# A change to a kernel

A Trainium2 kernel in Tile for eight cores. Each change is traced through the code before it is run; then its result is given, and at the end why.

## The inputs

From the reference program:

~~~python
kernel_name = 'mk_xattn_ffn_d1_seqx_r4_e438a9'
~~~

The reference program's inputs, by name, type and shape, before any split over the cores:

~~~text
x: bfloat16 [8, 512, 256]
ctx_1024: bfloat16 [8, 512, 256]
L0_xattn_Wq: bfloat16 [256, 256]
L0_xattn_bq: bfloat16 [256]
L0_xattn_Wk: bfloat16 [256, 256]
L0_xattn_bk: bfloat16 [256]
L0_xattn_Wv: bfloat16 [256, 256]
L0_xattn_bv: bfloat16 [256]
L0_xattn_gamma: bfloat16 [256]
L0_xattn_beta: bfloat16 [256]
L0_ffn_gate_w: bfloat16 [8, 256]
L0_ffn_expert_w: bfloat16 [8, 256, 256]
~~~

## The kernel

This version passes the check below.

~~~python
from concourse import mybir
BF = mybir.dt.bfloat16
F32 = mybir.dt.float32
I32 = mybir.dt.int32
U32 = mybir.dt.uint32
ALU = mybir.AluOpType
AF = mybir.ActivationFunctionType
def input_shard_spec():
    sp = (("core_a", "core_b", "hbm"), None, None)
    return {"x": sp, "ctx_1024": sp}
def kernel(tc, ins, outs):
    nc = tc.nc
    with (
        tc.sbuf_pool(name="const", bufs=1) as cp,
        tc.sbuf_pool(name="work", bufs=2) as wp,
        tc.sbuf_pool(name="ptile", bufs=8) as pp,
        tc.psum_pool(name="spsum", bufs=2) as sp,
        tc.psum_pool(name="apsum", bufs=1) as ap_,
        tc.psum_pool(name="xpsum", bufs=1) as xp,
        tc.psum_pool(name="mpsum", bufs=2) as mp,
        tc.manual_schedule(),
    ):
        _body(tc, nc, ins, outs[0], cp, wp, pp, sp, ap_, xp, mp)
def _body(tc, nc, ins, out, cp, wp, pp, sp, ap_, xp, mp):
    x, ctx = ins["x"], ins["ctx_1024"]
    x_sb = cp.tile([128, 4, 256], BF, name="x_sb")
    ctxT = cp.tile([128, 2, 512], BF, name="ctxT")
    wkT = cp.tile([128, 2, 256], BF, name="wkT")
    wqT = cp.tile([128, 2, 256], BF, name="wqT")
    wvT = cp.tile([128, 2, 256], BF, name="wvT")
    weT = cp.tile([128, 2, 2048], BF, name="weT")
    rows = cp.tile([1, 3, 256], BF, name="rows")
    gb = cp.tile([128, 2, 256], BF, name="gb")
    gw = cp.tile([8, 256], BF, name="gw")
    xr = x[0].rearrange("(c p) f -> p c f", p=128)
    nc.sync.dma_start(out=x_sb[:, 0, :], in_=xr[:, 0, :])
    nc.scalar.dma_start(out=x_sb[:, 1, :], in_=xr[:, 1, :])
    nc.sync.dma_start_transpose(out=ctxT[:], in_=ctx[0])
    nc.sync.dma_start_transpose(out=wkT[:], in_=ins["L0_xattn_Wk"][:, :])
    nc.sync.dma_start_transpose(out=wqT[:], in_=ins["L0_xattn_Wq"][:, :])
    nc.sync.dma_start_transpose(out=wvT[:], in_=ins["L0_xattn_Wv"][:, :])
    nc.sync.dma_start_transpose(out=weT[:], in_=ins["L0_ffn_expert_w"][:, :, :].rearrange("e f h -> (e f) h"))
    onesm = cp.tile([128, 512], BF, name="onesm")
    ident = cp.tile([128, 128], BF, name="ident")
    negI = cp.tile([128, 128], BF, name="negI")
    iota8 = cp.tile([128, 8], F32, name="iota8")
    iotai = cp.tile([128, 9], I32, name="iotai")
    pbit = cp.tile([128, 1], I32, name="pbit")
    mask = cp.tile([128, 2], F32, name="mask")
    V = cp.tile([128, 4, 16, 32], BF, name="V")
    xb = cp.tile([128, 4, 256], BF, name="xb")
    st1 = cp.tile([128, 4, 6], F32, name="st1")
    mv1 = cp.tile([128, 4, 2], F32, name="mv1")
    rs1 = cp.tile([128, 4], F32, name="rs1")
    xn = cp.tile([128, 4, 256], BF, name="xn")
    KT = cp.tile([128, 2, 512], BF, name="KT")
    QT = cp.tile([128, 2, 2, 512], BF, name="QT")
    xnT = cp.tile([128, 2, 512], BF, name="xnT")
    gT = cp.tile([128, 2, 8], BF, name="gT")
    warm = cp.tile([1, 1], F32, name="warm")
    mhalf = cp.tile([128, 4], F32, name="mhalf")
    nc.vector.memset(onesm[:], 1.0)
    nc.vector.memset(mhalf[:], -0.5)
    nc.scalar.activation(out=warm[:], in_=onesm[0:1, 0:1], func=AF.Exp)
    nc.gpsimd.iota(iotai[:, 8:9], [[0, 1]], base=0, channel_multiplier=1)
    nc.gpsimd.dma_start(out=rows[:, 0, :], in_=ins["L0_xattn_bk"][:].unsqueeze(0))
    nc.gpsimd.affine_select(out=ident[:], in_=onesm[:, 0:128], compare_op=ALU.is_equal, fill=0.0, base=0, pattern=[[-1, 128]], channel_multiplier=1)
    nc.gpsimd.dma_start(out=rows[:, 1, :], in_=ins["L0_xattn_bq"][:].unsqueeze(0))
    nc.gpsimd.dma_start(out=x_sb[:, 2:4, :], in_=xr[:, 2:4, :])
    nc.vector.tensor_scalar(out=pbit[:], in0=iotai[:, 8:9], scalar1=16, scalar2=None, op0=ALU.bitwise_and)
    nc.vector.memset(V[:].rearrange("p a b c -> p (a b c)").bitcast(U32), 0)
    nc.vector.tensor_scalar(out=mask[:, 1:2], in0=pbit[:], scalar1=1.0 / 16.0, scalar2=None, op0=ALU.mult)
    nc.vector.tensor_scalar(out=mask[:, 0:1], in0=pbit[:], scalar1=-1.0 / 16.0, scalar2=1.0, op0=ALU.mult, op1=ALU.add)
    def rstd(dst, var):
        nc.vector.tensor_scalar_add(dst, var, 1e-5)
        nc.gpsimd.tensor_tensor(out=dst, in0=dst, in1=mhalf[:, 0 : dst.shape[1]], op=ALU.pow)
    def ln1a(cs):
        for c in cs:
            nc.vector.bn_stats(st1[:, c, :], x_sb[:, c, :])
        for c in cs:
            nc.vector.bn_aggr(mv1[:, c, :], st1[:, c, :])
        lo, hi = cs[0], cs[-1] + 1
        rstd(rs1[:, lo:hi], mv1[:, lo:hi, 1])
    def ln1b(c):
        nc.vector.tensor_scalar(out=xn[:, c, :], in0=x_sb[:, c, :], scalar1=mv1[:, c, 0:1], scalar2=rs1[:, c : c + 1], op0=ALU.subtract, op1=ALU.mult)
    def dummy(k, n=512):
        ps = sp.tile([128, 1024], F32, name="S")
        for _ in range(k):
            nc.tensor.matmul(ps[:, 0:n], lhsT=onesm[:, 0:128], rhs=onesm[:, 0:n], start=True, stop=True, skip_group_check=True)
    def gates():
        gps = mp.tile([128, 512], F32, name="m")
        for b in range(2):
            nc.tensor.matmul(gps[:, b * 8 : b * 8 + 8], lhsT=gw[:, b * 128 : (b + 1) * 128], rhs=ident[0:8, 0:8], start=True, stop=True, skip_group_check=True)
        nc.vector.tensor_copy(gT[:], gps[:, 0:16].rearrange("p (b e) -> p b e", b=2))
    def proj_bias(ps, i, b, n):
        nc.tensor.matmul(ps[:, 0:n], lhsT=rows[:, i, b * 128 : (b + 1) * 128], rhs=onesm[0:1, 0:n], start=True, stop=False)
    def kproj(ps, b, k0, kn, eng):
        for kb in range(2):
            nc.tensor.matmul(ps[:, 0:kn], lhsT=wkT[:, kb, b * 128 : (b + 1) * 128], rhs=ctxT[:, kb, k0 : k0 + kn], start=False, stop=kb == 1)
        if eng == "act":
            nc.scalar.activation(out=KT[:, b, k0 : k0 + kn], in_=ps[:, 0:kn], func=AF.Copy)
        else:
            nc.vector.tensor_copy(KT[:, b, k0 : k0 + kn], ps[:, 0:kn])
    def xtr(cs):
        n = len(cs) * 128
        ps = xp.tile([128, 2, 256], BF, name="x")
        for i, c in enumerate(cs):
            for kb in range(2):
                nc.tensor.transpose(ps[:, kb, i * 128 : (i + 1) * 128], xn[:, c, kb * 128 : (kb + 1) * 128], ident[:])
        nc.vector.tensor_copy(xnT[:, :, cs[0] * 128 : (cs[-1] + 1) * 128], ps[:, :, 0:n])
    def qproj(ps, b, q0, qn, eng="dve"):
        for kb in range(2):
            nc.tensor.matmul(ps[:, 0:qn], lhsT=wqT[:, kb, b * 128 : (b + 1) * 128], rhs=xnT[:, kb, q0 : q0 + qn], start=False, stop=kb == 1)
        for par in range(2):
            if eng == "both" and par == 0:
                nc.scalar.activation(out=QT[:, b, par, q0 : q0 + qn], in_=ps[:, 0:qn], func=AF.Copy, scale=mask[:, par : par + 1])
            else:
                nc.vector.tensor_scalar(out=QT[:, b, par, q0 : q0 + qn], in0=ps[:, 0:qn], scalar1=mask[:, par : par + 1], scalar2=None, op0=ALU.mult)
    def vproj(kc):
        ps = mp.tile([128, 512], F32, name="m")
        for kb in range(2):
            nc.tensor.matmul(ps[:, 0:256], lhsT=ctxT[:, kb, kc * 128 : (kc + 1) * 128], rhs=wvT[:, kb, :], start=kb == 0, stop=False)
        nc.tensor.matmul(ps[:, 0:256], lhsT=onesm[0:1, 0:128], rhs=rows[:, 2, :], start=False, stop=True)
        nc.vector.tensor_copy(V[:, kc, :, 0:16], ps[:, 0:256].rearrange("p (h d) -> p h d", h=16))
    tiles = [(0, (2 * kp, 2 * kp + 1), qq) for qq in range(4) for kp in range(2)]
    tiles += [(c, (kc,), qh) for c in range(1, 4) for qh in range(2) for kc in range(4)]
    def rhs_cols(t, src):
        c, kcs, qq = t
        if c == 0:
            return src[:, qq * 128 : (qq + 1) * 128]
        return src.rearrange("p (r q) -> p q r", q=16)[:, 8 * qq : 8 * qq + 8, :]
    def qk(t):
        c, kcs, qq = t
        b = c // 2
        S = sp.tile([128, 1024], F32, name="S")
        w = 512 // len(kcs) // 2
        for kk, kc in enumerate(kcs):
            for par in range(2):
                for gi in range(2):
                    g = 2 * (c % 2) + gi
                    o = gi * 512 + (kk * 2 + par) * w
                    dst = S[:, o : o + w]
                    if c:
                        dst = dst.rearrange("p (q r) -> p q r", r=32)
                    nc.tensor.matmul(
                        dst,
                        lhsT=KT[32 * g : 32 * g + 32, b, kc * 128 : (kc + 1) * 128],
                        rhs=rhs_cols(t, QT[32 * g : 32 * g + 32, b, par, :]),
                        start=True, stop=True, skip_group_check=True,
                        tile_position=(32 * g, 0),
                    )
        return S
    def ex(S):
        P = pp.tile([128, 1024], BF, name="P")
        nc.scalar.activation(out=P[:], in_=S[:], func=AF.Exp)
        return P
    def pv(acc, P, t):
        c, kcs, qq = t
        w = 512 // len(kcs) // 2
        for kk, kc in enumerate(kcs):
            for hl in range(4):
                gi, par = hl // 2, hl % 2
                o = gi * 512 + (kk * 2 + par) * w
                nc.tensor.matmul(acc[32 * hl : 32 * hl + 32, qq * w : (qq + 1) * w], lhsT=V[:, kc, 4 * c + hl, :], rhs=P[:, o : o + w], start=kc == 0, stop=kc == 3, tile_position=(0, 32 * hl), skip_group_check=True)
    ctxs = {}
    def zpart(c, acc, h):
        if c not in ctxs:
            ctxs[c] = dict(
                zt=wp.tile([128, 16, 32], F32, name="zt"),
                rec=wp.tile([128, 16], F32, name="rec"),
                y=wp.tile([128, 256], BF, name="y"),
                s1=wp.tile([128, 12], F32, name="s1"),
            )
        d = ctxs[c]
        zt, rec, y, s1 = d["zt"], d["rec"], d["y"], d["s1"]
        q = slice(8 * h, 8 * h + 8)
        f = slice(128 * h, 128 * h + 128)
        if c == 0:
            if h == 0:
                nc.vector.transpose(zt[:], acc[:].rearrange("p (r q) -> p q r", q=16))
        else:
            nc.vector.transpose(zt[:, q, :], acc[:, 256 * h : 256 * h + 256].rearrange("p (q r) -> p q r", r=32))
        nc.vector.reciprocal(rec[:, q], zt[:, q, 16])
        eng = nc.vector if c == 3 else nc.gpsimd
        eng.tensor_tensor(out=zt[:, q, 0:16], in0=zt[:, q, 0:16], in1=rec[:, q].unsqueeze(2).to_broadcast([128, 8, 16]), op=ALU.mult)
        eng.tensor_tensor(out=y[:, f].rearrange("p (q d) -> p q d", d=16), in0=zt[:, q, 0:16], in1=xn[:, c, f].rearrange("p (q d) -> p q d", d=16), op=ALU.add)
    def post(c):
        last = c == 3
        d = ctxs[c]
        y, s1 = d["y"], d["s1"]
        m1 = wp.tile([128, 2], F32, name="m1")
        r1 = wp.tile([128, 1], F32, name="r1")
        for h in range(2):
            nc.vector.bn_stats(s1[:, 6 * h : 6 * h + 6], y[:, 128 * h : 128 * h + 128])
        nc.vector.bn_aggr(m1[:], s1[:])
        rstd(r1[:], m1[:, 1:2])
        t = wp.tile([128, 256], F32, name="t")
        nc.vector.scalar_tensor_tensor(out=t[:], in0=y[:], scalar=m1[:, 0:1], in1=gb[:, 0, :], op0=ALU.subtract, op1=ALU.mult)
        yield
        x2 = wp.tile([128, 256], BF, name="x2")
        sm = wp.tile([128, 1], BF, name="sm")
        with nc.allow_low_precision(reason="row sum feeds a bf16 matmul operand"):
            nc.vector.scalar_tensor_tensor(out=x2[:], in0=t[:], scalar=r1[:], in1=xb[:, c, :], op0=ALU.mult, op1=ALU.add, accum_out=sm[:])
        ps = mp.tile([128, 512], F32, name="m")
        for kb in range(2):
            sl = ps[:, kb * 128 : (kb + 1) * 128]
            nc.tensor.matmul(sl, lhsT=x2[:, kb * 128 : (kb + 1) * 128], rhs=ident[:], start=True, stop=False, skip_group_check=True)
            nc.tensor.matmul(sl, lhsT=sm[:].to_broadcast([128, 128]), rhs=negI[:], start=False, stop=True, skip_group_check=True)
        if not last:
            yield
        x2T = wp.tile([128, 2, 128], BF, name="x2T")
        nc.vector.tensor_copy(x2T[:], ps[:, 0:256].rearrange("p (k q) -> p k q", k=2))
        gps = mp.tile([128, 512], F32, name="m")
        for kb in range(2):
            nc.tensor.matmul(gps[:, 0:8], lhsT=x2T[:, kb, :], rhs=gT[:, kb, :], start=kb == 0, stop=kb == 1)
        s2 = wp.tile([128, 6], F32, name="s2")
        m2 = wp.tile([128, 2], F32, name="m2")
        r2 = wp.tile([128, 1], F32, name="r2")
        nc.vector.bn_stats(s2[:], x2[:])
        nc.vector.bn_aggr(m2[:], s2[:])
        rstd(r2[:], m2[:, 1:2])
        if not last:
            yield
        sc = wp.tile([128, 8], F32, name="sc")
        mx = wp.tile([128, 8], F32, name="mx")
        ix = wp.tile([128, 8], U32, name="ix")
        oh = wp.tile([128, 8], F32, name="oh")
        nc.vector.tensor_copy(sc[:], gps[:, 0:8])
        nc.vector.max(mx[:], sc[:])
        nc.vector.max_index(ix[:], mx[:], sc[:])
        nc.vector.tensor_scalar(out=oh[:], in0=iota8[:], scalar1=ix[:, 0:1], scalar2=None, op0=ALU.is_equal)
        sel = xp.tile([128, 512], F32, name="x")
        nc.tensor.matmul(sel[:, 0:256], lhsT=ident[:], rhs=x2[:], start=True, stop=False)
        accq = []
        def accumulate(stop):
            tmp = accq.pop(0)
            for i in range(2):
                nc.tensor.matmul(sel[:, 0:256], lhsT=ident[:], rhs=tmp[:, i, :], start=False, stop=stop and i == 1)
        for n in range(4):
            if last:
                big = sp.tile([128, 1024], F32, name="S") if n % 2 == 0 else big
                eps_ = big[:, (n % 2) * 512 : (n % 2) * 512 + 512]
            else:
                eps_ = mp.tile([128, 512], F32, name="m")[:]
            for kb in range(2):
                nc.tensor.matmul(eps_, lhsT=x2T[:, kb, :], rhs=weT[:, kb, n * 512 : (n + 1) * 512], start=kb == 0, stop=kb == 1)
            tmp = wp.tile([128, 2, 256], BF, name="tmp%d" % n)
            if last and n % 2 == 1:
                for i in range(2):
                    e = 2 * n + i
                    nc.scalar.activation(out=tmp[:, i, :], in_=eps_[:, i * 256 : (i + 1) * 256], func=AF.Copy, scale=oh[:, e : e + 1])
            else:
                nc.vector.tensor_tensor(out=tmp[:], in0=eps_.rearrange("p (e f) -> p e f", e=2), in1=oh[:, 2 * n : 2 * n + 2].unsqueeze(2).to_broadcast([128, 2, 256]), op=ALU.mult)
            accq.append(tmp)
            if not last:
                if n > 0:
                    accumulate(False)
                yield
        while accq:
            accumulate(len(accq) == 1)
        mr = wp.tile([128, 1], F32, name="mr")
        xq = wp.tile([128, 256], BF, name="xq")
        nc.vector.tensor_tensor(out=mr[:], in0=m2[:, 0:1], in1=r2[:], op=ALU.mult)
        nc.vector.tensor_scalar(out=xq[:], in0=x2[:], scalar1=mr[:], scalar2=None, op0=ALU.subtract)
        if not last:
            yield
        o = wp.tile([128, 256], BF, name="o")
        nc.vector.scalar_tensor_tensor(out=o[:], in0=sel[:, 0:256], scalar=r2[:], in1=xq[:], op0=ALU.mult, op1=ALU.add)
        every = wp.tile([128, 8, 256], BF, name="every")
        with tc.collective(replica_groups=[list(range(8))], shared_outs=[every[:]], sems=1) as cc:
            (recv,) = cc.sems
            cc.remote_dma_broadcast_einops(every[:], o[:], remote_sem=recv, repeat="R p f -> S p R f")
            cc.wait_inc(recv, 16, acquire=[every[:]])
        nc.sync.dma_start(out=out[:, c * 128 : (c + 1) * 128, :].rearrange("r p f -> p r f"), in_=every[:])
    dummy(7)
    ln1a([0])
    kps = mp.tile([128, 512], F32, name="m")
    proj_bias(kps, 0, 0, 256)
    qps = mp.tile([128, 512], F32, name="m")
    proj_bias(qps, 1, 0, 128)
    ln1a([1])
    ln1b(0)
    xtr([0])
    ln1b(1)
    kproj(kps, 0, 0, 256, "act")
    qproj(qps, 0, 0, 128, "both")
    kps = mp.tile([128, 512], F32, name="m")
    proj_bias(kps, 0, 0, 256)
    kproj(kps, 0, 256, 256, "dve")
    S = [qk(tiles[0])]
    nc.gpsimd.dma_start(out=rows[:, 2, :], in_=ins["L0_xattn_bv"][:].unsqueeze(0))
    xtr([1])
    S.append(qk(tiles[1]))
    ln1a([2, 3])
    qps = mp.tile([128, 512], F32, name="m")
    proj_bias(qps, 1, 0, 128)
    qproj(qps, 0, 128, 128)
    nc.gpsimd.dma_start(out=gb[:, 0, :], in_=ins["L0_xattn_gamma"][:].unsqueeze(0).to_broadcast([128, 256]))
    nc.gpsimd.dma_start(out=gb[:, 1, :], in_=ins["L0_xattn_beta"][:].unsqueeze(0).to_broadcast([128, 256]))
    nc.gpsimd.dma_start(out=gw[:], in_=ins["L0_ffn_gate_w"][:, :])
    nc.gpsimd.iota(iotai[:, 0:8], [[1, 8]], base=0, channel_multiplier=0)
    def early():
        ln1b(2)
        ln1b(3)
        vproj(0)
        yield
        xtr([2, 3])
        vproj(1)
        ps = mp.tile([128, 512], F32, name="m")
        proj_bias(ps, 1, 0, 256)
        qproj(ps, 0, 256, 256)
        yield
        nc.vector.memset(V[:, :, :, 16:17], 1.0)
        vproj(2)
        vproj(3)
        yield
        for c in range(4):
            nc.gpsimd.tensor_tensor(out=xb[:, c, :], in0=x_sb[:, c, :], in1=gb[:, 1, :], op=ALU.add)
        nc.vector.tensor_copy(iota8[:], iotai[:, 0:8])
        nc.vector.tensor_scalar(out=negI[:], in0=ident[:], scalar1=-1.0 / 256.0, scalar2=None, op0=ALU.mult)
        yield
        gates()
        yield
        ps = mp.tile([128, 512], F32, name="m")
        proj_bias(ps, 0, 1, 512)
        kproj(ps, 1, 0, 512, "dve")
        yield
        ps = mp.tile([128, 512], F32, name="m")
        proj_bias(ps, 1, 1, 512)
        qproj(ps, 1, 0, 512)
    fillers = [early()]
    def step():
        for g in list(fillers):
            try:
                next(g)
                break
            except StopIteration:
                fillers.remove(g)
    accs = {}
    pend = []
    def drain_pv():
        P, t = pend.pop(0)
        c, kcs, qq = t
        if c not in accs:
            accs[c] = ap_.tile([128, 512], F32, name="acc")
        pv(accs[c], P, t)
        if kcs[-1] == 3:
            if c == 0 and qq == 3:
                zpart(c, accs[c], 0)
                zpart(c, accs[c], 1)
                fillers.append(post(c))
            elif c > 0:
                zpart(c, accs[c], qq)
                if qq == 1:
                    fillers.append(post(c))
    N = len(tiles)
    for n in range(N):
        P = ex(S[n])
        if n == 0:
            step()
        if n + 2 < N:
            S.append(qk(tiles[n + 2]))
        if n >= 4 and n % 2 == 0:
            while pend:
                drain_pv()
        pend.append((P, tiles[n]))
        if n:
            step()
    while pend:
        drain_pv()
    for g in fillers:
        for _ in g:
            pass
~~~

## The check

Each version is built for the chip and then run in the instruction-level simulator with its race detector on. The run must end, and the outputs must be finite and agree with the reference within bounds. A version can fail by a data race, a semaphore race, a deadlock, NaN or inf, wrong values, a read of memory that it has not written, or a refusal by the build. The simulator fills memory that was never written with NaN and refuses most reads of bytes that still belong to an earlier tile. Tile gives a tile its slot at its first write; tiles of one tag take their slots in the order in which the code first writes them, while other ready work may be reordered; a deadlock over slots is found when the kernel is built. The race detector takes semaphore waits and drains, with what follows from them, as order. Queue order serves between TensorE's matmuls and transposes, except in the row-tile case below; on another engine it does not order a compute instruction's write after an earlier compute instruction's read, whatever the distance. It also counts as data races, when nothing orders them, two engines on one PSUM bank and 32-partition quadrant, reads included; two matmuls from different row tiles of one tiling mode into one bank and quadrant; and two Pool instructions in which different Q7 cores both read or both write the same 16 partitions, the cores being counted from each operand's start partition. A wait on an engine's compute instruction covers its earlier compute instructions. Most reads of SBUF or PSUM bytes last written under another tensor's name are refused, padding included.

## Change 1, to the kernel above

~~~diff
--- before.py
+++ after.py
@@ -5,6 +5,7 @@
 U32 = mybir.dt.uint32
 ALU = mybir.AluOpType
 AF = mybir.ActivationFunctionType
+ET = mybir.EngineType
 def input_shard_spec():
     sp = (("core_a", "core_b", "hbm"), None, None)
     return {"x": sp, "ctx_1024": sp}
@@ -14,14 +15,13 @@
         tc.sbuf_pool(name="const", bufs=1) as cp,
         tc.sbuf_pool(name="work", bufs=2) as wp,
         tc.sbuf_pool(name="ptile", bufs=8) as pp,
-        tc.psum_pool(name="spsum", bufs=2) as sp,
+        tc.psum_pool(name="spsum", bufs=3) as sp,
         tc.psum_pool(name="apsum", bufs=1) as ap_,
-        tc.psum_pool(name="xpsum", bufs=1) as xp,
-        tc.psum_pool(name="mpsum", bufs=2) as mp,
-        tc.manual_schedule(),
+        tc.psum_pool(name="mpsum", bufs=1) as mp,
+        tc.manual_schedule(engines={ET.Pool, ET.Activation, ET.SP}),
     ):
-        _body(tc, nc, ins, outs[0], cp, wp, pp, sp, ap_, xp, mp)
-def _body(tc, nc, ins, out, cp, wp, pp, sp, ap_, xp, mp):
+        _body(tc, nc, ins, outs[0], cp, wp, pp, sp, ap_, mp)
+def _body(tc, nc, ins, out, cp, wp, pp, sp, ap_, mp):
     x, ctx = ins["x"], ins["ctx_1024"]
     x_sb = cp.tile([128, 4, 256], BF, name="x_sb")
     ctxT = cp.tile([128, 2, 512], BF, name="ctxT")
@@ -44,33 +44,28 @@
     ident = cp.tile([128, 128], BF, name="ident")
     negI = cp.tile([128, 128], BF, name="negI")
     iota8 = cp.tile([128, 8], F32, name="iota8")
-    iotai = cp.tile([128, 9], I32, name="iotai")
-    pbit = cp.tile([128, 1], I32, name="pbit")
-    mask = cp.tile([128, 2], F32, name="mask")
+    iotai = cp.tile([128, 8], I32, name="iotai")
     V = cp.tile([128, 4, 16, 32], BF, name="V")
     xb = cp.tile([128, 4, 256], BF, name="xb")
     st1 = cp.tile([128, 4, 6], F32, name="st1")
     mv1 = cp.tile([128, 4, 2], F32, name="mv1")
     rs1 = cp.tile([128, 4], F32, name="rs1")
     xn = cp.tile([128, 4, 256], BF, name="xn")
-    KT = cp.tile([128, 2, 512], BF, name="KT")
-    QT = cp.tile([128, 2, 2, 512], BF, name="QT")
+    KT = cp.tile([128, 4, 512], BF, name="KT")
+    QT = cp.tile([128, 4, 512], BF, name="QT")
     xnT = cp.tile([128, 2, 512], BF, name="xnT")
+    biasc = cp.tile([128, 8], F32, name="biasc")
     gT = cp.tile([128, 2, 8], BF, name="gT")
     warm = cp.tile([1, 1], F32, name="warm")
     mhalf = cp.tile([128, 4], F32, name="mhalf")
     nc.vector.memset(onesm[:], 1.0)
     nc.vector.memset(mhalf[:], -0.5)
     nc.scalar.activation(out=warm[:], in_=onesm[0:1, 0:1], func=AF.Exp)
-    nc.gpsimd.iota(iotai[:, 8:9], [[0, 1]], base=0, channel_multiplier=1)
     nc.gpsimd.dma_start(out=rows[:, 0, :], in_=ins["L0_xattn_bk"][:].unsqueeze(0))
     nc.gpsimd.affine_select(out=ident[:], in_=onesm[:, 0:128], compare_op=ALU.is_equal, fill=0.0, base=0, pattern=[[-1, 128]], channel_multiplier=1)
     nc.gpsimd.dma_start(out=rows[:, 1, :], in_=ins["L0_xattn_bq"][:].unsqueeze(0))
     nc.gpsimd.dma_start(out=x_sb[:, 2:4, :], in_=xr[:, 2:4, :])
-    nc.vector.tensor_scalar(out=pbit[:], in0=iotai[:, 8:9], scalar1=16, scalar2=None, op0=ALU.bitwise_and)
     nc.vector.memset(V[:].rearrange("p a b c -> p (a b c)").bitcast(U32), 0)
-    nc.vector.tensor_scalar(out=mask[:, 1:2], in0=pbit[:], scalar1=1.0 / 16.0, scalar2=None, op0=ALU.mult)
-    nc.vector.tensor_scalar(out=mask[:, 0:1], in0=pbit[:], scalar1=-1.0 / 16.0, scalar2=1.0, op0=ALU.mult, op1=ALU.add)
     def rstd(dst, var):
         nc.vector.tensor_scalar_add(dst, var, 1e-5)
         nc.gpsimd.tensor_tensor(out=dst, in0=dst, in1=mhalf[:, 0 : dst.shape[1]], op=ALU.pow)
@@ -83,85 +78,74 @@
         rstd(rs1[:, lo:hi], mv1[:, lo:hi, 1])
     def ln1b(c):
         nc.vector.tensor_scalar(out=xn[:, c, :], in0=x_sb[:, c, :], scalar1=mv1[:, c, 0:1], scalar2=rs1[:, c : c + 1], op0=ALU.subtract, op1=ALU.mult)
+    def dup(ap, c):
+        p = ap.shape[0]
+        return ap[:, 64 * c : 64 * c + 64].rearrange("p (h d) -> p h d", d=16).unsqueeze(2).to_broadcast([p, 4, 2, 16])
     def dummy(k, n=512):
-        ps = sp.tile([128, 1024], F32, name="S")
+        ps = ap_.tile([128, 512], F32, name="acc")
         for _ in range(k):
             nc.tensor.matmul(ps[:, 0:n], lhsT=onesm[:, 0:128], rhs=onesm[:, 0:n], start=True, stop=True, skip_group_check=True)
+    def biases(bps):
+        for i in range(2):
+            for c in range(4):
+                j = 4 * i + c
+                nc.tensor.matmul(bps[:, j : j + 1], lhsT=dup(rows[:, i, :], c), rhs=onesm[0:1, 0:1], start=True, stop=True, skip_group_check=True)
+        nc.vector.tensor_copy(biasc[:], bps[:, 0:8])
     def gates():
         gps = mp.tile([128, 512], F32, name="m")
         for b in range(2):
             nc.tensor.matmul(gps[:, b * 8 : b * 8 + 8], lhsT=gw[:, b * 128 : (b + 1) * 128], rhs=ident[0:8, 0:8], start=True, stop=True, skip_group_check=True)
         nc.vector.tensor_copy(gT[:], gps[:, 0:16].rearrange("p (b e) -> p b e", b=2))
-    def proj_bias(ps, i, b, n):
-        nc.tensor.matmul(ps[:, 0:n], lhsT=rows[:, i, b * 128 : (b + 1) * 128], rhs=onesm[0:1, 0:n], start=True, stop=False)
-    def kproj(ps, b, k0, kn, eng):
+    def proj(dst, i, w, src, ps, c, o, n, eng):
         for kb in range(2):
-            nc.tensor.matmul(ps[:, 0:kn], lhsT=wkT[:, kb, b * 128 : (b + 1) * 128], rhs=ctxT[:, kb, k0 : k0 + kn], start=False, stop=kb == 1)
+            nc.tensor.matmul(ps[:, 0:n], lhsT=dup(w[:, kb, :], c), rhs=src[:, kb, o : o + n], start=kb == 0, stop=kb == 1, skip_group_check=True)
+        bias = biasc[:, 4 * i + c : 4 * i + c + 1]
         if eng == "act":
-            nc.scalar.activation(out=KT[:, b, k0 : k0 + kn], in_=ps[:, 0:kn], func=AF.Copy)
-        else:
-            nc.vector.tensor_copy(KT[:, b, k0 : k0 + kn], ps[:, 0:kn])
-    def xtr(cs):
+            nc.scalar.activation(out=dst[:, c, o : o + n], in_=ps[:, 0:n], func=AF.Identity, bias=bias, scale=1.0)
+        else:
+            nc.vector.tensor_scalar(out=dst[:, c, o : o + n], in0=ps[:, 0:n], scalar1=bias, scalar2=None, op0=ALU.add)
+    def xtr(pool, nm, cs):
         n = len(cs) * 128
-        ps = xp.tile([128, 2, 256], BF, name="x")
+        ps = pool.tile([128, 2, 256], BF, name="xps", tag=nm)
         for i, c in enumerate(cs):
             for kb in range(2):
                 nc.tensor.transpose(ps[:, kb, i * 128 : (i + 1) * 128], xn[:, c, kb * 128 : (kb + 1) * 128], ident[:])
         nc.vector.tensor_copy(xnT[:, :, cs[0] * 128 : (cs[-1] + 1) * 128], ps[:, :, 0:n])
-    def qproj(ps, b, q0, qn, eng="dve"):
+    def vproj(kc, ps):
         for kb in range(2):
-            nc.tensor.matmul(ps[:, 0:qn], lhsT=wqT[:, kb, b * 128 : (b + 1) * 128], rhs=xnT[:, kb, q0 : q0 + qn], start=False, stop=kb == 1)
-        for par in range(2):
-            if eng == "both" and par == 0:
-                nc.scalar.activation(out=QT[:, b, par, q0 : q0 + qn], in_=ps[:, 0:qn], func=AF.Copy, scale=mask[:, par : par + 1])
-            else:
-                nc.vector.tensor_scalar(out=QT[:, b, par, q0 : q0 + qn], in0=ps[:, 0:qn], scalar1=mask[:, par : par + 1], scalar2=None, op0=ALU.mult)
-    def vproj(kc):
-        ps = mp.tile([128, 512], F32, name="m")
-        for kb in range(2):
-            nc.tensor.matmul(ps[:, 0:256], lhsT=ctxT[:, kb, kc * 128 : (kc + 1) * 128], rhs=wvT[:, kb, :], start=kb == 0, stop=False)
-        nc.tensor.matmul(ps[:, 0:256], lhsT=onesm[0:1, 0:128], rhs=rows[:, 2, :], start=False, stop=True)
-        nc.vector.tensor_copy(V[:, kc, :, 0:16], ps[:, 0:256].rearrange("p (h d) -> p h d", h=16))
-    tiles = [(0, (2 * kp, 2 * kp + 1), qq) for qq in range(4) for kp in range(2)]
-    tiles += [(c, (kc,), qh) for c in range(1, 4) for qh in range(2) for kc in range(4)]
-    def rhs_cols(t, src):
-        c, kcs, qq = t
-        if c == 0:
-            return src[:, qq * 128 : (qq + 1) * 128]
-        return src.rearrange("p (r q) -> p q r", q=16)[:, 8 * qq : 8 * qq + 8, :]
+            nc.tensor.matmul(ps, lhsT=ctxT[:, kb, kc * 128 : (kc + 1) * 128], rhs=wvT[:, kb, :], start=kb == 0, stop=False, skip_group_check=True)
+        nc.tensor.matmul(ps, lhsT=onesm[0:1, 0:128], rhs=rows[:, 2, :], start=False, stop=True, skip_group_check=True)
+        nc.vector.tensor_copy(V[:, kc, :, 0:16], ps.rearrange("p (h d) -> p h d", h=16))
+    pairs = [(0, (0, 1, 2, 3), qq) for qq in range(4)]
+    pairs += [(c, (2 * kp, 2 * kp + 1), qh) for c in range(1, 4) for qh in range(2) for kp in range(2)]
+    NP = len(pairs)
     def qk(t):
         c, kcs, qq = t
-        b = c // 2
-        S = sp.tile([128, 1024], F32, name="S")
-        w = 512 // len(kcs) // 2
+        S = [sp.tile([128, 1024], F32, name="S") for _ in range(2)]
+        w = 512 // len(kcs)
         for kk, kc in enumerate(kcs):
-            for par in range(2):
-                for gi in range(2):
-                    g = 2 * (c % 2) + gi
-                    o = gi * 512 + (kk * 2 + par) * w
-                    dst = S[:, o : o + w]
-                    if c:
-                        dst = dst.rearrange("p (q r) -> p q r", r=32)
-                    nc.tensor.matmul(
-                        dst,
-                        lhsT=KT[32 * g : 32 * g + 32, b, kc * 128 : (kc + 1) * 128],
-                        rhs=rhs_cols(t, QT[32 * g : 32 * g + 32, b, par, :]),
-                        start=True, stop=True, skip_group_check=True,
-                        tile_position=(32 * g, 0),
-                    )
+            for hl in range(4):
+                o = (hl % 2) * 512 + kk * w
+                dst = S[hl // 2][:, o : o + w]
+                src = QT[32 * hl : 32 * hl + 32, c, :]
+                if c:
+                    dst = dst.rearrange("p (q r) -> p q r", r=32)
+                    src = src.rearrange("p (r q) -> p q r", q=16)[:, 8 * qq : 8 * qq + 8, :]
+                else:
+                    src = src[:, qq * 128 : (qq + 1) * 128]
+                nc.tensor.matmul(dst, lhsT=KT[32 * hl : 32 * hl + 32, c, kc * 128 : (kc + 1) * 128], rhs=src, start=True, stop=True, skip_group_check=True, tile_position=(32 * hl, 0))
         return S
     def ex(S):
         P = pp.tile([128, 1024], BF, name="P")
-        nc.scalar.activation(out=P[:], in_=S[:], func=AF.Exp)
+        nc.scalar.activation(out=P[:], in_=S[:], func=AF.Exp, scale=0.5)
         return P
     def pv(acc, P, t):
         c, kcs, qq = t
-        w = 512 // len(kcs) // 2
+        w = 512 // len(kcs)
         for kk, kc in enumerate(kcs):
             for hl in range(4):
-                gi, par = hl // 2, hl % 2
-                o = gi * 512 + (kk * 2 + par) * w
-                nc.tensor.matmul(acc[32 * hl : 32 * hl + 32, qq * w : (qq + 1) * w], lhsT=V[:, kc, 4 * c + hl, :], rhs=P[:, o : o + w], start=kc == 0, stop=kc == 3, tile_position=(0, 32 * hl), skip_group_check=True)
+                o = (hl % 2) * 512 + kk * w
+                nc.tensor.matmul(acc[32 * hl : 32 * hl + 32, qq * w : (qq + 1) * w], lhsT=V[:, kc, 4 * c + hl, :], rhs=P[hl // 2][:, o : o + w], start=kc == 0, stop=kc == 3, tile_position=(0, 32 * hl), skip_group_check=True)
     ctxs = {}
     def zpart(c, acc, h):
         if c not in ctxs:
@@ -181,17 +165,16 @@
         else:
             nc.vector.transpose(zt[:, q, :], acc[:, 256 * h : 256 * h + 256].rearrange("p (q r) -> p q r", r=32))
         nc.vector.reciprocal(rec[:, q], zt[:, q, 16])
-        eng = nc.vector if c == 3 else nc.gpsimd
+        eng = nc.gpsimd if h == 0 or c < 3 else nc.vector
         eng.tensor_tensor(out=zt[:, q, 0:16], in0=zt[:, q, 0:16], in1=rec[:, q].unsqueeze(2).to_broadcast([128, 8, 16]), op=ALU.mult)
         eng.tensor_tensor(out=y[:, f].rearrange("p (q d) -> p q d", d=16), in0=zt[:, q, 0:16], in1=xn[:, c, f].rearrange("p (q d) -> p q d", d=16), op=ALU.add)
+        nc.vector.bn_stats(s1[:, 6 * h : 6 * h + 6], y[:, f])
     def post(c):
         last = c == 3
         d = ctxs[c]
         y, s1 = d["y"], d["s1"]
         m1 = wp.tile([128, 2], F32, name="m1")
         r1 = wp.tile([128, 1], F32, name="r1")
-        for h in range(2):
-            nc.vector.bn_stats(s1[:, 6 * h : 6 * h + 6], y[:, 128 * h : 128 * h + 128])
         nc.vector.bn_aggr(m1[:], s1[:])
         rstd(r1[:], m1[:, 1:2])
         t = wp.tile([128, 256], F32, name="t")
@@ -201,18 +184,28 @@
         sm = wp.tile([128, 1], BF, name="sm")
         with nc.allow_low_precision(reason="row sum feeds a bf16 matmul operand"):
             nc.vector.scalar_tensor_tensor(out=x2[:], in0=t[:], scalar=r1[:], in1=xb[:, c, :], op0=ALU.mult, op1=ALU.add, accum_out=sm[:])
-        ps = mp.tile([128, 512], F32, name="m")
+        if not last:
+            yield
+        m = mp.tile([128, 512], F32, name="m")
         for kb in range(2):
-            sl = ps[:, kb * 128 : (kb + 1) * 128]
+            sl = m[:, kb * 128 : (kb + 1) * 128]
             nc.tensor.matmul(sl, lhsT=x2[:, kb * 128 : (kb + 1) * 128], rhs=ident[:], start=True, stop=False, skip_group_check=True)
             nc.tensor.matmul(sl, lhsT=sm[:].to_broadcast([128, 128]), rhs=negI[:], start=False, stop=True, skip_group_check=True)
+        x2T = wp.tile([128, 2, 128], BF, name="x2T")
+        nc.vector.tensor_copy(x2T[:], m[:, 0:256].rearrange("p (k q) -> p k q", k=2))
         if not last:
             yield
-        x2T = wp.tile([128, 2, 128], BF, name="x2T")
-        nc.vector.tensor_copy(x2T[:], ps[:, 0:256].rearrange("p (k q) -> p k q", k=2))
-        gps = mp.tile([128, 512], F32, name="m")
+        gps = m[:, 256:264]
         for kb in range(2):
-            nc.tensor.matmul(gps[:, 0:8], lhsT=x2T[:, kb, :], rhs=gT[:, kb, :], start=kb == 0, stop=kb == 1)
+            nc.tensor.matmul(gps, lhsT=x2T[:, kb, :], rhs=gT[:, kb, :], start=kb == 0, stop=kb == 1, skip_group_check=True)
+        sc = wp.tile([128, 8], F32, name="sc")
+        mx = wp.tile([128, 8], F32, name="mx")
+        ix = wp.tile([128, 8], U32, name="ix")
+        oh = wp.tile([128, 8], F32 if last else BF, name="ohl" if last else "oh")
+        nc.vector.tensor_copy(sc[:], gps)
+        nc.vector.max(mx[:], sc[:])
+        nc.vector.max_index(ix[:], mx[:], sc[:])
+        nc.vector.tensor_scalar(out=oh[:], in0=iota8[:], scalar1=ix[:, 0:1], scalar2=None, op0=ALU.is_equal)
         s2 = wp.tile([128, 6], F32, name="s2")
         m2 = wp.tile([128, 2], F32, name="m2")
         r2 = wp.tile([128, 1], F32, name="r2")
@@ -221,51 +214,56 @@
         rstd(r2[:], m2[:, 1:2])
         if not last:
             yield
-        sc = wp.tile([128, 8], F32, name="sc")
-        mx = wp.tile([128, 8], F32, name="mx")
-        ix = wp.tile([128, 8], U32, name="ix")
-        oh = wp.tile([128, 8], F32, name="oh")
-        nc.vector.tensor_copy(sc[:], gps[:, 0:8])
-        nc.vector.max(mx[:], sc[:])
-        nc.vector.max_index(ix[:], mx[:], sc[:])
-        nc.vector.tensor_scalar(out=oh[:], in0=iota8[:], scalar1=ix[:, 0:1], scalar2=None, op0=ALU.is_equal)
-        sel = xp.tile([128, 512], F32, name="x")
-        nc.tensor.matmul(sel[:, 0:256], lhsT=ident[:], rhs=x2[:], start=True, stop=False)
-        accq = []
-        def accumulate(stop):
-            tmp = accq.pop(0)
-            for i in range(2):
-                nc.tensor.matmul(sel[:, 0:256], lhsT=ident[:], rhs=tmp[:, i, :], start=False, stop=stop and i == 1)
-        for n in range(4):
-            if last:
-                big = sp.tile([128, 1024], F32, name="S") if n % 2 == 0 else big
-                eps_ = big[:, (n % 2) * 512 : (n % 2) * 512 + 512]
-            else:
-                eps_ = mp.tile([128, 512], F32, name="m")[:]
-            for kb in range(2):
-                nc.tensor.matmul(eps_, lhsT=x2T[:, kb, :], rhs=weT[:, kb, n * 512 : (n + 1) * 512], start=kb == 0, stop=kb == 1)
-            tmp = wp.tile([128, 2, 256], BF, name="tmp%d" % n)
-            if last and n % 2 == 1:
+        mr = wp.tile([128, 1], F32, name="mr")
+        xq = wp.tile([128, 256], BF, name="xq")
+        if last:
+            sel = m[:, 0:256]
+            nc.tensor.matmul(sel, lhsT=ident[:], rhs=x2[:], start=True, stop=False, skip_group_check=True)
+            tmps = []
+            for n in range(4):
+                if n % 2 == 0:
+                    big = sp.tile([128, 1024], F32, name="S")
+                e_ = big[:, (n % 2) * 512 : (n % 2) * 512 + 512]
+                for kb in range(2):
+                    nc.tensor.matmul(e_, lhsT=x2T[:, kb, :], rhs=weT[:, kb, n * 512 : (n + 1) * 512], start=kb == 0, stop=kb == 1)
+                tmp = wp.tile([128, 2, 256], BF, name="tmp%d" % n)
+                if n % 2 == 1:
+                    for i in range(2):
+                        e = 2 * n + i
+                        nc.scalar.activation(out=tmp[:, i, :], in_=e_[:, i * 256 : (i + 1) * 256], func=AF.Copy, scale=oh[:, e : e + 1])
+                else:
+                    nc.vector.tensor_tensor(out=tmp[:], in0=e_.rearrange("p (e f) -> p e f", e=2), in1=oh[:, 2 * n : 2 * n + 2].unsqueeze(2).to_broadcast([128, 2, 256]), op=ALU.mult)
+                tmps.append(tmp)
+            for n, tmp in enumerate(tmps):
+                for i in range(2):
+                    nc.tensor.matmul(sel, lhsT=ident[:], rhs=tmp[:, i, :], start=False, stop=n == 3 and i == 1, skip_group_check=True)
+        else:
+            sel = m[:, 256:512]
+            for n in range(4):
+                ohb = m[:, 0:256]
                 for i in range(2):
                     e = 2 * n + i
-                    nc.scalar.activation(out=tmp[:, i, :], in_=eps_[:, i * 256 : (i + 1) * 256], func=AF.Copy, scale=oh[:, e : e + 1])
-            else:
-                nc.vector.tensor_tensor(out=tmp[:], in0=eps_.rearrange("p (e f) -> p e f", e=2), in1=oh[:, 2 * n : 2 * n + 2].unsqueeze(2).to_broadcast([128, 2, 256]), op=ALU.mult)
-            accq.append(tmp)
-            if not last:
-                if n > 0:
-                    accumulate(False)
+                    nc.tensor.matmul(ohb[:, i * 128 : (i + 1) * 128], lhsT=oh[:, e : e + 1].to_broadcast([128, 128]), rhs=ident[:], start=True, stop=True, skip_group_check=True)
+                xm = wp.tile([128, 2, 2, 128], BF, name="xm")
+                nc.vector.tensor_tensor(
+                    out=xm[:],
+                    in0=ohb.rearrange("p (e q) -> p e q", e=2).unsqueeze(1).to_broadcast([128, 2, 2, 128]),
+                    in1=x2T[:].unsqueeze(2).to_broadcast([128, 2, 2, 128]),
+                    op=ALU.mult,
+                )
+                for i in range(2):
+                    e = 2 * n + i
+                    for kb in range(2):
+                        nc.tensor.matmul(sel, lhsT=xm[:, kb, i, :], rhs=weT[:, kb, e * 256 : (e + 1) * 256], start=e == 0 and kb == 0, stop=e == 7 and kb == 1, skip_group_check=True)
                 yield
-        while accq:
-            accumulate(len(accq) == 1)
-        mr = wp.tile([128, 1], F32, name="mr")
-        xq = wp.tile([128, 256], BF, name="xq")
         nc.vector.tensor_tensor(out=mr[:], in0=m2[:, 0:1], in1=r2[:], op=ALU.mult)
-        nc.vector.tensor_scalar(out=xq[:], in0=x2[:], scalar1=mr[:], scalar2=None, op0=ALU.subtract)
-        if not last:
-            yield
+        if last:
+            nc.vector.tensor_scalar(out=xq[:], in0=x2[:], scalar1=mr[:], scalar2=None, op0=ALU.subtract)
+        else:
+            nc.vector.tensor_scalar(out=xq[:], in0=x2[:], scalar1=r2[:], scalar2=mr[:], op0=ALU.mult, op1=ALU.subtract)
+            nc.vector.tensor_tensor(out=xq[:], in0=xq[:], in1=x2[:], op=ALU.add)
         o = wp.tile([128, 256], BF, name="o")
-        nc.vector.scalar_tensor_tensor(out=o[:], in0=sel[:, 0:256], scalar=r2[:], in1=xq[:], op0=ALU.mult, op1=ALU.add)
+        nc.vector.scalar_tensor_tensor(out=o[:], in0=sel, scalar=r2[:], in1=xq[:], op0=ALU.mult, op1=ALU.add)
         every = wp.tile([128, 8, 256], BF, name="every")
         with tc.collective(replica_groups=[list(range(8))], shared_outs=[every[:]], sems=1) as cc:
             (recv,) = cc.sems
@@ -274,76 +272,74 @@
         nc.sync.dma_start(out=out[:, c * 128 : (c + 1) * 128, :].rearrange("r p f -> p r f"), in_=every[:])
     dummy(7)
     ln1a([0])
-    kps = mp.tile([128, 512], F32, name="m")
-    proj_bias(kps, 0, 0, 256)
-    qps = mp.tile([128, 512], F32, name="m")
-    proj_bias(qps, 1, 0, 128)
+    m0 = mp.tile([128, 512], F32, name="m")
+    biases(m0)
     ln1a([1])
     ln1b(0)
-    xtr([0])
+    xtr(ap_, "acc", [0])
     ln1b(1)
-    kproj(kps, 0, 0, 256, "act")
-    qproj(qps, 0, 0, 128, "both")
-    kps = mp.tile([128, 512], F32, name="m")
-    proj_bias(kps, 0, 0, 256)
-    kproj(kps, 0, 256, 256, "dve")
-    S = [qk(tiles[0])]
+    S0 = sp.tile([128, 1024], F32, name="S")
+    proj(KT, 0, wkT, ctxT, S0[:, 0:512], 0, 0, 512, "act")
+    proj(QT, 1, wqT, xnT, S0[:, 512:1024], 0, 0, 128, "dve")
+    S = qk(pairs[0])
+    xtr(ap_, "acc", [1])
+    m1_ = mp.tile([128, 512], F32, name="m")
+    proj(QT, 1, wqT, xnT, m1_, 0, 128, 128, "dve")
     nc.gpsimd.dma_start(out=rows[:, 2, :], in_=ins["L0_xattn_bv"][:].unsqueeze(0))
-    xtr([1])
-    S.append(qk(tiles[1]))
     ln1a([2, 3])
-    qps = mp.tile([128, 512], F32, name="m")
-    proj_bias(qps, 1, 0, 128)
-    qproj(qps, 0, 128, 128)
+    ln1b(2)
+    ln1b(3)
     nc.gpsimd.dma_start(out=gb[:, 0, :], in_=ins["L0_xattn_gamma"][:].unsqueeze(0).to_broadcast([128, 256]))
     nc.gpsimd.dma_start(out=gb[:, 1, :], in_=ins["L0_xattn_beta"][:].unsqueeze(0).to_broadcast([128, 256]))
     nc.gpsimd.dma_start(out=gw[:], in_=ins["L0_ffn_gate_w"][:, :])
-    nc.gpsimd.iota(iotai[:, 0:8], [[1, 8]], base=0, channel_multiplier=0)
+    nc.gpsimd.iota(iotai[:], [[1, 8]], base=0, channel_multiplier=0)
+    def kq(i, c):
+        ps = mp.tile([128, 512], F32, name="m")
+        if i == 0:
+            proj(KT, 0, wkT, ctxT, ps, c, 0, 512, "dve")
+        else:
+            proj(QT, 1, wqT, xnT, ps, c, 0, 512, "dve")
     def early():
-        ln1b(2)
-        ln1b(3)
-        vproj(0)
-        yield
-        xtr([2, 3])
-        vproj(1)
+        xtr(ap_, "acc", [2, 3])
         ps = mp.tile([128, 512], F32, name="m")
-        proj_bias(ps, 1, 0, 256)
-        qproj(ps, 0, 256, 256)
+        proj(QT, 1, wqT, xnT, ps, 0, 256, 256, "dve")
+        yield
+        ps = mp.tile([128, 512], F32, name="m")
+        vproj(0, ps[:, 0:256])
+        vproj(1, ps[:, 256:512])
         yield
         nc.vector.memset(V[:, :, :, 16:17], 1.0)
-        vproj(2)
-        vproj(3)
-        yield
+        ps = mp.tile([128, 512], F32, name="m")
+        vproj(2, ps[:, 0:256])
+        vproj(3, ps[:, 256:512])
+        yield
+        kq(0, 1)
+        yield
+        kq(1, 1)
         for c in range(4):
             nc.gpsimd.tensor_tensor(out=xb[:, c, :], in0=x_sb[:, c, :], in1=gb[:, 1, :], op=ALU.add)
-        nc.vector.tensor_copy(iota8[:], iotai[:, 0:8])
+        nc.vector.tensor_copy(iota8[:], iotai[:])
         nc.vector.tensor_scalar(out=negI[:], in0=ident[:], scalar1=-1.0 / 256.0, scalar2=None, op0=ALU.mult)
         yield
         gates()
         yield
-        ps = mp.tile([128, 512], F32, name="m")
-        proj_bias(ps, 0, 1, 512)
-        kproj(ps, 1, 0, 512, "dve")
-        yield
-        ps = mp.tile([128, 512], F32, name="m")
-        proj_bias(ps, 1, 1, 512)
-        qproj(ps, 1, 0, 512)
+        for c in (2, 3):
+            for i in range(2):
+                kq(i, c)
+                yield
     fillers = [early()]
     def step():
         for g in list(fillers):
             try:
                 next(g)
-                break
             except StopIteration:
                 fillers.remove(g)
     accs = {}
-    pend = []
-    def drain_pv():
-        P, t = pend.pop(0)
-        c, kcs, qq = t
+    def do_pv(k, Ps):
+        c, kcs, qq = pairs[k]
         if c not in accs:
             accs[c] = ap_.tile([128, 512], F32, name="acc")
-        pv(accs[c], P, t)
+        pv(accs[c], Ps, pairs[k])
         if kcs[-1] == 3:
             if c == 0 and qq == 3:
                 zpart(c, accs[c], 0)
@@ -353,21 +349,20 @@
                 zpart(c, accs[c], qq)
                 if qq == 1:
                     fillers.append(post(c))
-    N = len(tiles)
-    for n in range(N):
-        P = ex(S[n])
-        if n == 0:
-            step()
-        if n + 2 < N:
-            S.append(qk(tiles[n + 2]))
-        if n >= 4 and n % 2 == 0:
-            while pend:
-                drain_pv()
-        pend.append((P, tiles[n]))
-        if n:
-            step()
-    while pend:
-        drain_pv()
-    for g in fillers:
-        for _ in g:
-            pass
+    Ps = {}
+    for k in range(NP):
+        P0 = ex(S[0])
+        nS = qk(pairs[k + 1]) if k + 1 < NP else None
+        P1 = ex(S[1])
+        Ps[k] = (P0, P1)
+        S = nS
+        if k == 2:
+            do_pv(0, Ps[0])
+            do_pv(1, Ps[1])
+        elif k > 2:
+            do_pv(k - 1, Ps[k - 1])
+        step()
+        step()
+    do_pv(NP - 1, Ps[NP - 1])
+    while fillers:
+        step()
~~~

### Trace

1. Hunks in order.
 - `spsum` goes from 2 to 3 bufs, `mpsum` from 2 to 1, `xpsum` is gone, and manual scheduling is limited to Pool, Activation and SP.
 - `mask`/`pbit` are removed; KT and QT become [128,4,512]; `biasc` is new.
 - `dup`, `biases` and `proj` replace `proj_bias`, `kproj` and `qproj`; `xtr` and `dummy` use tag "acc".
 - `vproj` takes a slice. `pairs` replaces `tiles`. `qk` writes two S tiles, and `ex` scales by 0.5.
 - `zpart` takes over bn_stats.
 - `post` keeps one `m` tile for transposes, gate scores, `ohb` and `sel`.
 - `early`, `step` and the main loop are rearranged.

2. PSUM space: S is 4 KiB, so two banks × 3 = 6. acc takes 1 and m takes 1. The total is 8 banks, exactly the memory. It fits.

3. S slots: does `qk` stall for ever with three slots? `S0` takes slot 0; `qk(pairs[0])` takes slots 1 and 2. At k=0, `ex(S[0])` comes first, then `qk(pairs[1])`: its first tile takes slot 0 after the two `proj` readers, and its second takes slot 1 after that `ex`. Activation order is `ex(S[0])`, `ex(S[1])`. A middle trip, k=7, is the same: the first tile takes the slot freed by P1 of k=6, the second that of P0 of k=7. The last trip calls no `qk`. No cycle. At k=2 six P tiles are live, and eight are available.

4. Are the operands ready when emitted? `NP` is 4+12=16. `early` runs two segments per trip.
 - k=0: QT columns 256:512, V 0 and 1. k=1: V 2 and 3 with the ones column, then KT c=1. k=2: QT c=1 and gates. k=3: c=2. k=4: c=3.
 - `qk(pairs[2])` at k=1 reads QT 256:384, already written. `qk(pairs[4])` at k=3 reads c=1, `pairs[8]` at k=7 reads c=2, `pairs[12]` at k=11 reads c=3; all come later than their writers.
 - `do_pv(0)` at k=2 follows all four V blocks.

 No read precedes its writer.

5. One m slot with `step` now advancing every filler: can two holders overlap? `post(0)` is appended at k=4; its first two segments run beside the last two `kq` calls and touch no m. It takes m at k=5, runs n=0,1 at k=6, n=2,3 at k=7, and ends on the first step of k=8. `post(1)` is appended at k=8 and takes m at k=9. `post(2)` takes m at k=13 and ends in the final loop; `post(3)` takes m afterwards. Holders never overlap, so no slot cycle appears.

6. acc tag: dummy, three `xtr`, then accs[0..3] in turn, each read by `zpart` before the next is first written. This closes.

7. Row tiles in `qk`: hl 0 and 1 write the two banks of the first tile, hl 2 and 3 those of the second. Within one `qk` call, no bank receives two row tiles. The head is duplicated over 32 rows, so scores double, and `scale=0.5` undoes that. Widths are 4×128 or 2×256, 512 each; `pv` uses the same offsets.

8. New operands. `dup` gives lhsT three free dims, 4×2×16 = 128 columns. `AF.Identity` takes a [128,1] bias from SBUF. `xm` reads only one tensor from PSUM (`ohb`), the other from SBUF, with three free dims each. `scalar1=r2, scalar2=mr` are both F32, so of the same dtype, which the Vector page of the Trainium skill requires of two pointer scalars. The printed lines show no refusal.

9. Accumulation flags inside m for c<3. `sel = m[:, 256:512]` and `ohb = m[:, 0:256]` lie in one 2 KiB bank, over all 128 partitions. `sel` is one group across all four n: `start=e == 0 and kb == 0, stop=e == 7 and kb == 1`. Between its parts each n issues two `ohb` matmuls with `start=True`. Does that start reach `sel`? The PSUM page of the Trainium skill says that a first-matmul flag clears the written-bits of the whole bank over the quadrants written, whichever columns it writes, and that a later matmul without the flag then overwrites where the bit is clear.

 By hand:
 - n=0: `ohb` starts; `sel` starts at e=0, kb=0, and three more matmuls add. `sel` holds experts 0 and 1.
 - n=1: the `ohb` starts clear the bits on columns 256:512. e=2, kb=0 has `start=False`, finds clear bits and overwrites; the other three add. `sel` holds experts 2 and 3 only.
 - n=2: likewise, experts 4 and 5 only.
 - n=3: likewise. The final `sel` holds experts 6 and 7 only.

10. Could a reordering of TensorE save this? `xm` has two slots, so the `xm` of n=2 waits for the n=0 `sel` matmuls. The `ohb` of n=3 must follow the read of the n=2 `ohb` by that `xm`. So the n=3 start always falls after the n=0 group part, and experts 0 and 1 are lost on every such order. In written order, experts 0 to 5 are lost. `skip_group_check=True` is set on these matmuls, so the group check does not stop the run.

11. Effect: `xm` is zero except for the token's chosen expert. A token whose expert is 0 to 5 gets `sel` = 0, finite, and `o` becomes only `xq` = x2·r2 − mr + x2. The expert term is absent for most tokens of blocks 0 to 2. No NaN arises, because overwritten PSUM is still written.

12. Elsewhere: for `last`, `sel` starts after the gates are read, and the experts go to S tiles, so no foreign start falls in its bank. The transposes of m finish each kb group before the next start, in code order. Two `vproj` groups share a bank, with the second start after the first stop in code order; a reorder on TensorE could harm them in the same way, but that is only possible, not certain. `ohb` writes and `xm` reads in one bank are serialised by Tile's bank-level dependencies, so no race appears.

13. Weighing: slots, readiness and operands close. The certain fault is the `ohb` start inside the open `sel` group. It gives finite wrong outputs for the first three row blocks, and the comparison with the reference should be what fails.

Verdict before the run: it gives wrong values (chance of passing: 4 in 100).

### Result

The version was refused by the build.

~~~text
AssertionError: matmul: the stationary operand (lhsT) lowers to [[768, 1], [16, 4], [0, 2], [1, 16]], which must be a [K, M] pattern with exactly one free dimension (got 4 dims including the partition dim); slice or rearrange lhsT so its free dims merge (the compiler back end: "RHS AP can only have one free dimension")
~~~

## Trying a fix

The message rejects a stationary operand with more than one free dimension. Its `[768, 1]` is `rows`, 3×256 elements on one partition; `[16, 4], [0, 2], [1, 16]` are the free dims from the added `dup`, used as `lhsT` in `biases`. The zero step cannot merge with its neighbours. Step 8 counted 128 columns and missed this. `proj` makes the same slip with `wkT` and `wqT`. A repair can supply duplicated columns contiguously: copies into `rowsD`, `wkD` and `wqD` keep the doubled-head layout. Step 9's fault stands behind it: each later `ohb` start clears the bits under `sel`. It is mended too, by keeping all four `xm` and opening `sel` on the last one, which depends on the last `ohb` start.

~~~diff
--- before.py
+++ after.py
@@ -55,4 +55,7 @@
     QT = cp.tile([128, 4, 512], BF, name="QT")
     xnT = cp.tile([128, 2, 512], BF, name="xnT")
+    wkD = cp.tile([128, 2, 512], BF, name="wkD")
+    wqD = cp.tile([128, 2, 512], BF, name="wqD")
+    rowsD = cp.tile([1, 2, 512], BF, name="rowsD")
     biasc = cp.tile([128, 8], F32, name="biasc")
     gT = cp.tile([128, 2, 8], BF, name="gT")
@@ -79,7 +82,7 @@
     def ln1b(c):
         nc.vector.tensor_scalar(out=xn[:, c, :], in0=x_sb[:, c, :], scalar1=mv1[:, c, 0:1], scalar2=rs1[:, c : c + 1], op0=ALU.subtract, op1=ALU.mult)
-    def dup(ap, c):
-        p = ap.shape[0]
-        return ap[:, 64 * c : 64 * c + 64].rearrange("p (h d) -> p h d", d=16).unsqueeze(2).to_broadcast([p, 4, 2, 16])
+    def dup(dst, src):
+        p = src.shape[0]
+        nc.vector.tensor_copy(dst.rearrange("p (h r d) -> p h r d", r=2, d=16), src.rearrange("p (h d) -> p h d", d=16).unsqueeze(2).to_broadcast([p, 16, 2, 16]))
     def dummy(k, n=512):
         ps = ap_.tile([128, 512], F32, name="acc")
@@ -88,7 +91,8 @@
     def biases(bps):
         for i in range(2):
+            dup(rowsD[:, i, :], rows[:, i, :])
             for c in range(4):
                 j = 4 * i + c
-                nc.tensor.matmul(bps[:, j : j + 1], lhsT=dup(rows[:, i, :], c), rhs=onesm[0:1, 0:1], start=True, stop=True, skip_group_check=True)
+                nc.tensor.matmul(bps[:, j : j + 1], lhsT=rowsD[:, i, c * 128 : (c + 1) * 128], rhs=onesm[0:1, 0:1], start=True, stop=True, skip_group_check=True)
         nc.vector.tensor_copy(biasc[:], bps[:, 0:8])
     def gates():
@@ -99,5 +103,5 @@
     def proj(dst, i, w, src, ps, c, o, n, eng):
         for kb in range(2):
-            nc.tensor.matmul(ps[:, 0:n], lhsT=dup(w[:, kb, :], c), rhs=src[:, kb, o : o + n], start=kb == 0, stop=kb == 1, skip_group_check=True)
+            nc.tensor.matmul(ps[:, 0:n], lhsT=w[:, kb, c * 128 : (c + 1) * 128], rhs=src[:, kb, o : o + n], start=kb == 0, stop=kb == 1, skip_group_check=True)
         bias = biasc[:, 4 * i + c : 4 * i + c + 1]
         if eng == "act":
@@ -240,4 +244,5 @@
         else:
             sel = m[:, 256:512]
+            xms = []
             for n in range(4):
                 ohb = m[:, 0:256]
@@ -245,5 +250,5 @@
                     e = 2 * n + i
                     nc.tensor.matmul(ohb[:, i * 128 : (i + 1) * 128], lhsT=oh[:, e : e + 1].to_broadcast([128, 128]), rhs=ident[:], start=True, stop=True, skip_group_check=True)
-                xm = wp.tile([128, 2, 2, 128], BF, name="xm")
+                xm = wp.tile([128, 2, 2, 128], BF, name="xm%d" % n)
                 nc.vector.tensor_tensor(
                     out=xm[:],
@@ -252,9 +257,11 @@
                     op=ALU.mult,
                 )
+                xms.append(xm)
+                yield
+            for n in (3, 2, 1, 0):
                 for i in range(2):
                     e = 2 * n + i
                     for kb in range(2):
-                        nc.tensor.matmul(sel, lhsT=xm[:, kb, i, :], rhs=weT[:, kb, e * 256 : (e + 1) * 256], start=e == 0 and kb == 0, stop=e == 7 and kb == 1, skip_group_check=True)
-                yield
+                        nc.tensor.matmul(sel, lhsT=xms[n][:, kb, i, :], rhs=weT[:, kb, e * 256 : (e + 1) * 256], start=e == 6 and kb == 0, stop=e == 1 and kb == 1, skip_group_check=True)
         nc.vector.tensor_tensor(out=mr[:], in0=m2[:, 0:1], in1=r2[:], op=ALU.mult)
         if last:
@@ -280,10 +287,14 @@
     ln1b(1)
     S0 = sp.tile([128, 1024], F32, name="S")
-    proj(KT, 0, wkT, ctxT, S0[:, 0:512], 0, 0, 512, "act")
-    proj(QT, 1, wqT, xnT, S0[:, 512:1024], 0, 0, 128, "dve")
+    for kb in range(2):
+        dup(wkD[:, kb, :], wkT[:, kb, :])
+    for kb in range(2):
+        dup(wqD[:, kb, :], wqT[:, kb, :])
+    proj(KT, 0, wkD, ctxT, S0[:, 0:512], 0, 0, 512, "act")
+    proj(QT, 1, wqD, xnT, S0[:, 512:1024], 0, 0, 128, "dve")
     S = qk(pairs[0])
     xtr(ap_, "acc", [1])
     m1_ = mp.tile([128, 512], F32, name="m")
-    proj(QT, 1, wqT, xnT, m1_, 0, 128, 128, "dve")
+    proj(QT, 1, wqD, xnT, m1_, 0, 128, 128, "dve")
     nc.gpsimd.dma_start(out=rows[:, 2, :], in_=ins["L0_xattn_bv"][:].unsqueeze(0))
     ln1a([2, 3])
@@ -297,11 +308,11 @@
         ps = mp.tile([128, 512], F32, name="m")
         if i == 0:
-            proj(KT, 0, wkT, ctxT, ps, c, 0, 512, "dve")
-        else:
-            proj(QT, 1, wqT, xnT, ps, c, 0, 512, "dve")
+            proj(KT, 0, wkD, ctxT, ps, c, 0, 512, "dve")
+        else:
+            proj(QT, 1, wqD, xnT, ps, c, 0, 512, "dve")
     def early():
         xtr(ap_, "acc", [2, 3])
         ps = mp.tile([128, 512], F32, name="m")
-        proj(QT, 1, wqT, xnT, ps, 0, 256, 256, "dve")
+        proj(QT, 1, wqD, xnT, ps, 0, 256, 256, "dve")
         yield
         ps = mp.tile([128, 512], F32, name="m")
~~~

Every `lhsT` now has one free dimension, and no `ohb` start can fall inside the open `sel` group, since its first matmul needs the last `xm`. The copies add 5 KiB per partition beside `rowsD` and `xm` buffers, well within SBUF. The yields are unchanged, so the `m` holders still do not overlap. The remaining risk is TensorE reordering between groups that share a bank, as in `vproj`, or another refusal that the build had not reached. Passing is somewhat likelier than not. Chance of passing: 60 in 100.

The patched version passed the check.

The run confirms that the build accepts the copied operands and that the outputs agree; the version was not run on a chip. The patch cures the refusal. No run tested the `sel` hunk alone. It gives up the `sel` matmuls between `ohb` rounds. The forecast's "The copies add 5 KiB" is wrong: `wkD` and `wqD` add 4 KiB, `rowsD` 2 KiB more. The forecast is also wrong to name `vproj` as a risk: the `tensor_copy` of the first group reads the bank that the second group's matmuls write, and Tile orders accesses by two engines to one bank of a tile, so the second start comes after the first group has ended and been read.

## Why change 1 failed

The deciding rule is the one that the build asserts: in a matmul such as these the stationary operand must lower, once the free dims that can merge have merged, to a [K, M] pattern with exactly one free dimension, so a column count of 128 is not enough. The kernel before the change kept it by taking plain slices such as `wkT[:, kb, b * 128 : (b + 1) * 128]`.

On a chip. The build refuses this version, so no program exists and nothing reaches a chip.

The trace in hindsight. Step 8 went wrong. It wrote "`dup` gives lhsT three free dims, 4×2×16 = 128 columns" and ended "The printed lines show no refusal". The pattern was read correctly, but its legality as a stationary operand was assumed from the column count. The printed code held a hint: the other `lhsT` operands are slices or one-column broadcasts with one free dim, and rearranged patterns, as in `qk`, appear only as moving operands and outputs. Step 13's weighing repeats the error. Step 12 is wrong that a reorder on TensorE could harm the two `vproj` groups: the vector copy between them reads their bank and keeps them apart. The verdict of wrong values named the wrong failure, since the build stopped before any value was computed.

Steps 9 to 11 name a second fault, `ohb` starts inside the open `sel` group. The PSUM page of the Trainium skill supports it; no run showed it, as the failing version was never simulated. The patched version lacks it: `sel` opens with a matmul that reads the last `xm`, so all `ohb` starts of the block come before.

To carry over. When a change builds a matmul's `lhsT` by broadcast or rearrange, write out its step and count pairs and merge them: in a matmul such as these more than one free dimension is refused, and a zero step between nonzero ones does not merge.
